# A change to a kernel

A Trainium2 kernel in Tile for eight cores. Each change is traced through the code before it is run; then its result is given, and at the end why.

## The inputs

From the reference program:

~~~python
kernel_name = 'mk_sandwich_d1_jaxref_r8_531cce'
~~~

The reference program's inputs, by name, type and shape, before any split over the cores:

~~~text
L0_attn_x: bfloat16 [4, 1024, 128]
L0_attn_wq: bfloat16 [128, 32]
L0_attn_bq: bfloat16 [32]
L0_attn_wqc: bfloat16 [32, 0]
L0_attn_bqc: bfloat16 [0]
L0_attn_wqr: bfloat16 [128, 128]
L0_attn_bqr: bfloat16 [128]
L0_attn_wkv: bfloat16 [128, 32]
L0_attn_bkv: bfloat16 [32]
L0_attn_wkr: bfloat16 [128, 128]
L0_attn_bkr: bfloat16 [128]
L0_attn_wkc: bfloat16 [32, 0]
L0_attn_bkc: bfloat16 [0]
L0_attn_wv: bfloat16 [32, 128]
L0_attn_bv: bfloat16 [128]
L0_attn_wo: bfloat16 [128, 128]
L0_attn_bo: bfloat16 [128]
L0_ffn_ln_scale: bfloat16 [128]
L0_ffn_ln_bias: bfloat16 [128]
L0_ffn_gate_w: bfloat16 [8, 128]
L0_ffn_Wg: bfloat16 [8, 128, 256]
L0_ffn_Wu: bfloat16 [8, 128, 256]
L0_ffn_Wd: bfloat16 [8, 256, 128]
L0_ffn_sWg: bfloat16 [128, 256]
L0_ffn_sWu: bfloat16 [128, 256]
L0_ffn_sWd: bfloat16 [256, 128]
~~~

## The kernel

This version passes the check below. Lines that stand in the diff are not repeated here, as marked.

~~~python
import math
import numpy as np
import ml_dtypes
import concourse.bass as bass
import concourse.tile as tile
from concourse import mybir
F32 = mybir.dt.float32
BF16 = mybir.dt.bfloat16
ACT = mybir.ActivationFunctionType
ALU = mybir.AluOpType
NE = 8
SCALE = 1.0 / math.sqrt(8.0)
def input_shard_spec():
    return {"L0_attn_x": (("core_a", "core_b"), None, None)}
def _tables():
    inv = 1.0 / 10000.0 ** (np.arange(0, 128, 2, dtype=np.float32) / 128)
    ang = np.arange(1024, dtype=np.float32)[:, None] * inv[None, :]
    emb = np.concatenate([ang, ang], axis=-1)
    cos = np.cos(emb).T.astype(np.float32)
    sin = np.sin(emb).T.astype(np.float32)
    sin[:64] *= -1.0
    cs = np.stack([cos, sin], axis=1)
    own = cs.reshape(128, 2, 4, 2, 2, 64)
    csk = cs.reshape(128, 2, 4, 256)
    csm = np.stack([np.concatenate([csk, own[:, :, :, :, h, :].reshape(128, 2, 4, 128)], axis=3).transpose(0, 2, 1, 3)
                    for h in range(2)])
    k = np.arange(128)[:, None]
    c = np.arange(128)[None, :]
    m = (c >= k).astype(np.float32)
    dm = np.stack([m[:, :64], m[:, 64:]])
    bf = ml_dtypes.bfloat16
    return csm.astype(bf), dm.astype(bf)
def kernel(tc, ins, outs):
    nc = tc.nc
    out = outs[0]
    g = {k: ins["L0_" + k] for k in (
        "attn_x", "attn_wqr", "attn_bqr", "attn_wkv", "attn_bkv", "attn_wkr", "attn_bkr",
        "attn_wv", "attn_bv", "attn_wo", "attn_bo", "ffn_ln_scale", "ffn_ln_bias",
        "ffn_gate_w", "ffn_Wg", "ffn_Wu", "ffn_Wd", "ffn_sWg", "ffn_sWu", "ffn_sWd")}
    x = g["attn_x"]
    csm_np, dm_np = _tables()
    csm_d = nc.inline_tensor(csm_np, name="csm_tab")
    dm_d = nc.inline_tensor(dm_np, name="dm_tab")
    idb_d = nc.inline_tensor(np.eye(128).astype(ml_dtypes.bfloat16), name="idb_tab")
    idf_d = nc.inline_tensor(np.eye(128).astype(np.float32), name="idf_tab")
# ... lines 46 to 59 stand in the diff
        def T(shape, dt, name):
            return cst.tile(shape, dt, name=name)
# ... lines 62 to 106 stand in the diff
        WD = T([128, 9, 2, 128], BF16, "WD")
        nc.sync.dma_start(out=WG[:, 8, :], in_=g["ffn_sWg"][:, :])
        nc.sync.dma_start(out=WU[:, 8, :], in_=g["ffn_sWu"][:, :])
        nc.sync.dma_start(out=WD[:, 8], in_=g["ffn_sWd"][:, :].rearrange("(i p) d -> p i d", p=128))
        nc.sync.dma_start(out=WG[:, 0:8, :], in_=g["ffn_Wg"].rearrange("n e i -> e n i"))
# ... lines 112 to 233 stand in the diff
            return kq[32 * r:32 * r + 32, j // 2, 128 * (j % 2):128 * (j % 2) + 128]
        def groups_of(c):
            per_m = [[(m, j, 2 * c if j <= 2 * c else 2 * c + 1, 128 if j <= 2 * c else 64) for j in range(2 * c + 2)] for m in range(4)]
            if c == 0:
                gs = [per_m[0] + per_m[1], per_m[2] + per_m[3]]
            elif c == 1:
                gs = per_m
            elif c == 2:
                gs = []
                for h in range(2):
                    gs += [per_m[2 * h][0:4], per_m[2 * h + 1][0:4], per_m[2 * h][4:6] + per_m[2 * h + 1][4:6]]
            else:
                gs = []
                for m in range(4):
                    gs += [per_m[m][0:4], per_m[m][4:8]]
            res = []
            for gr in gs:
                o, lst = 0, []
                for (m, j, q0, w) in gr:
                    lst.append((m, j, q0, w, o))
# ... lines 254 to 299 stand in the diff
            v = wrk.tile([128, 1], F32, name=name + "v")
            r_ = wrk.tile([128, 1], F32, name=name + "r")
            nc.vector.bn_stats(s6[:], src)
            nc.vector.bn_aggr(m2[:], s6[:])
# ... lines 304 to 345 stand in the diff
            nc.vector.reduce_sum(z[:], ex[:], axis=mybir.AxisListType.X)
# ... lines 347 to 386 stand in the diff
                                                 remote_sem=recv, repeat="R p f -> S p R f")
            cc.wait_inc(recv, inc, acquire=[ev[:]])
        ov = out.rearrange("b (c a h r) e -> b h a r c e", a=2, h=2, r=64)
        for s in range(8):
            for a in range(2):
                eng = nc.sync if a == 0 else nc.scalar
                eng.dma_start(out=ov[s // 2, s % 2, a], in_=ev[64 * a:64 * a + 64, s, :, :])
~~~

## The check

Each version is built for the chip and then run in the instruction-level simulator with its race detector on. The run must end, and the outputs must be finite and agree with the reference within bounds. A version can fail by a data race, a semaphore race, a deadlock, NaN or inf, wrong values, a read of memory that it has not written, or a refusal by the build. The simulator fills memory that was never written with NaN and refuses most reads of bytes that still belong to an earlier tile. Tile gives a tile its slot at its first write; tiles of one tag take their slots in the order in which the code first writes them, while other ready work may be reordered; a deadlock over slots is found when the kernel is built. The race detector takes semaphore waits and drains, with what follows from them, as order. Queue order serves between TensorE's matmuls and transposes, except in the row-tile case below; on another engine it does not order a compute instruction's write after an earlier compute instruction's read, whatever the distance. It also counts as data races, when nothing orders them, two engines on one PSUM bank and 32-partition quadrant, reads included; two matmuls from different row tiles of one tiling mode into one bank and quadrant; and two Pool instructions in which different Q7 cores both read or both write the same 16 partitions, the cores being counted from each operand's start partition. A wait on an engine's compute instruction covers its earlier compute instructions. Most reads of SBUF or PSUM bytes last written under another tensor's name are refused, padding included.

## Change 1, to the kernel above

~~~diff
--- before.py
+++ after.py
@@ -46,14 +46,16 @@
     pm = np.zeros((128, 4), np.float32)
     for p in range(128):
         pm[p, (p // 8) % 4] = 1.0
-    pm_d = nc.inline_tensor(pm, name="pm_tab")
+    pm_d = nc.inline_tensor(np.repeat(pm[:, :, None], 128, axis=2).astype(ml_dtypes.bfloat16), name="pm_tab")
     half = nc.sync.partition_id() % 2
     half_pe = nc.tensor.partition_id() % 2
     from contextlib import ExitStack
     with ExitStack() as es:
+        es.enter_context(tc.manual_schedule(engines={mybir.EngineType.PE, mybir.EngineType.Activation,
+                                                     mybir.EngineType.DVE, mybir.EngineType.Pool, mybir.EngineType.SP}))
         cst = es.enter_context(tc.sbuf_pool(name="cst", bufs=1))
         wrk = es.enter_context(tc.sbuf_pool(name="wrk", bufs=2))
-        ppool = es.enter_context(tc.sbuf_pool(name="pp", bufs=6))
+        ppool = es.enter_context(tc.sbuf_pool(name="pp", bufs=8))
         big = es.enter_context(tc.psum_pool(name="big", bufs=2))
         accp = es.enter_context(tc.psum_pool(name="accp", bufs=1))
         sml = es.enter_context(tc.psum_pool(name="sml", bufs=3))
@@ -62,45 +64,52 @@
         xk = T([128, 8, 128], BF16, "xk")
         xr = x[0].rearrange("(j p) e -> p j e", p=128)
         idb = T([128, 128], BF16, "idb")
-        wk = T([128, 2, 128], BF16, "wk")
-        wq = T([128, 2, 128], BF16, "wq")
+        wk = T([128, 192], BF16, "wk")
+        wq = T([128, 192], BF16, "wq")
         csm = T([128, 4, 2, 384], BF16, "csm")
-        brow = T([1, 2, 2, 128], BF16, "brow")
-        bkv = T([1, 32], BF16, "bkv")
-        wkv = T([128, 32], BF16, "wkv")
-        wv = T([33, 128], BF16, "wv")
+        rowa = T([4, 128], BF16, "rowa")
+        rowb = T([10, 128], BF16, "rowb")
+        wkv = T([128, 128], BF16, "wkv")
+        wv = T([128, 128], BF16, "wv")
         xo = T([128, 4, 128], BF16, "xo")
         dm = T([128, 64], BF16, "dm")
-        pmk = T([128, 4], F32, "pmk")
+        pmk = T([128, 4, 128], BF16, "pmk")
         idf = T([128, 128], F32, "idf")
         wob = T([128, 128], BF16, "wob")
         bo1 = T([1, 128], BF16, "bo1")
-        rows = T([10, 128], BF16, "rows")
+        vz = T([128, 8, 4, 160], BF16, "vz")
+        epsc = T([128, 1], F32, "epsc")
+        dum = T([128, 1], F32, "dum")
+        nc.gpsimd.memset(epsc[:], 1e-5)
+        nc.gpsimd.memset(rowa[:], 0.0)
+        nc.gpsimd.memset(wkv[:], 0.0)
+        nc.gpsimd.memset(wv[:], 0.0)
+        nc.vector.memset(vz[:].bitcast(F32), 0.0)
         nc.sync.dma_start(out=xk[:, 0:2, :], in_=xr[:, 0:2, :])
         nc.scalar.dma_start(out=xk[:, 2:4, :], in_=xr[:, 2:4, :])
-        nc.sync.dma_start(out=wk[:, 0, :], in_=g["attn_wkr"][:, :])
+        nc.sync.dma_start(out=wk[:, 0:128], in_=g["attn_wkr"][:, :])
         nc.scalar.dma_start(out=idb[:], in_=idb_d[:, :])
-        nc.gpsimd.dma_start(out=brow[:, 0, 0, :], in_=g["attn_bkr"][:].unsqueeze(0))
-        nc.gpsimd.dma_start(out=brow[:, 1, 0, :], in_=g["attn_bqr"][:].unsqueeze(0))
-        nc.scalar.dma_start(out=wq[:, 0, :], in_=g["attn_wqr"][:, :])
+        nc.gpsimd.dma_start(out=rowa[0:1, :], in_=g["attn_bkr"][:].unsqueeze(0))
+        nc.gpsimd.dma_start(out=rowa[1:2, :], in_=g["attn_bqr"][:].unsqueeze(0))
+        nc.gpsimd.dma_start(out=rowa[2:3, 0:32], in_=g["attn_bkv"][:].unsqueeze(0))
+        nc.gpsimd.dma_start(out=rowa[3:4, :], in_=g["attn_bv"][:].unsqueeze(0))
+        nc.scalar.dma_start(out=wq[:, 0:128], in_=g["attn_wqr"][:, :])
         nc.sync.dma_start(out=csm[:, 0], in_=csm_d[bass.ds(half, 1), :, 0].squeeze(0))
         nc.scalar.dma_start(out=xk[:, 4:8, :], in_=xr[:, 4:8, :])
         nc.sync.dma_start(out=csm[:, 1], in_=csm_d[bass.ds(half, 1), :, 1].squeeze(0))
-        nc.scalar.dma_start(out=wkv[:], in_=g["attn_wkv"][:, :])
+        nc.scalar.dma_start(out=wkv[:, 0:32], in_=g["attn_wkv"][:, :])
+        nc.sync.dma_start(out=pmk[:], in_=pm_d[:, :, :])
+        nc.scalar.dma_start(out=wv[0:32, :], in_=g["attn_wv"][:, :])
         nc.sync.dma_start(out=csm[:, 2:4], in_=csm_d[bass.ds(half, 1), :, 2:4].squeeze(0))
-        nc.gpsimd.dma_start(out=bkv[:], in_=g["attn_bkv"][:].unsqueeze(0))
-        nc.scalar.dma_start(out=wv[0:32, :], in_=g["attn_wv"][:, :])
-        nc.scalar.dma_start(out=wv[32:33, :], in_=g["attn_bv"][:].unsqueeze(0))
-        nc.sync.dma_start(out=pmk[:], in_=pm_d[:, :])
         nc.sync.dma_start(out=dm[:], in_=dm_d[bass.ds(half, 1), :, :].squeeze(0))
+        nc.sync.dma_start(out=wob[:], in_=g["attn_wo"][:, :])
+        nc.sync.dma_start(out=bo1[:], in_=g["attn_bo"][:].unsqueeze(0))
+        nc.sync.dma_start(out=rowb[0:8, :], in_=g["ffn_gate_w"][:, :])
+        nc.sync.dma_start(out=rowb[8:9, :], in_=g["ffn_ln_scale"][:].unsqueeze(0))
+        nc.sync.dma_start(out=rowb[9:10, :], in_=g["ffn_ln_bias"][:].unsqueeze(0))
         xov = x[0].rearrange("(c a h r) e -> h a r c e", a=2, h=2, r=64)
         for a in range(2):
             nc.sync.dma_start(out=xo[64 * a:64 * a + 64, :, :], in_=xov[bass.ds(half, 1), a].squeeze(0))
-        nc.sync.dma_start(out=wob[:], in_=g["attn_wo"][:, :])
-        nc.sync.dma_start(out=bo1[:], in_=g["attn_bo"][:].unsqueeze(0))
-        nc.sync.dma_start(out=rows[0:8, :], in_=g["ffn_gate_w"][:, :])
-        nc.sync.dma_start(out=rows[8:9, :], in_=g["ffn_ln_scale"][:].unsqueeze(0))
-        nc.sync.dma_start(out=rows[9:10, :], in_=g["ffn_ln_bias"][:].unsqueeze(0))
         nc.sync.dma_start(out=idf[:], in_=idf_d[:, :])
         WG = T([128, 9, 256], BF16, "WG")
         WU = T([128, 9, 256], BF16, "WU")
@@ -112,122 +121,135 @@
         nc.sync.dma_start(out=WU[:, 0:8, :], in_=g["ffn_Wu"].rearrange("n e i -> e n i"))
         for i in range(2):
             nc.sync.dma_start(out=WD[:, 0:8, i, :], in_=g["ffn_Wd"][:, 128 * i:128 * i + 128, :].rearrange("n p d -> p n d"))
-        mhalf = T([128, 8], F32, "mhalf")
-        nc.gpsimd.memset(mhalf[:], -0.5)
-        oneb = T([1, 256], BF16, "oneb")
-        nc.gpsimd.memset(oneb[:], 1.0)
-        ckv = T([33, 1024], BF16, "ckv")
-        nc.vector.memset(ckv[32:33, :], 1.0)
-        for i in range(2):
-            for w_ in (wk, wq):
-                nc.gpsimd.tensor_copy(w_[:, 1, 64 * i:64 * i + 64], w_[:, 0, 64 - 64 * i:128 - 64 * i])
-            nc.gpsimd.tensor_copy(brow[:, :, 1, 64 * i:64 * i + 64], brow[:, :, 0, 64 - 64 * i:128 - 64 * i])
         st = T([128, 8, 6], F32, "st")
         mv = T([128, 8, 2], F32, "mv")
         rs = T([128, 8], F32, "rs")
-        ve = T([128, 8], F32, "ve")
+        sd = T([128, 8], F32, "sd")
         xn = T([128, 8, 128], BF16, "xn")
         xnT = T([128, 8, 128], BF16, "xnT")
         xnv = xnT[:].rearrange("p j (h r) -> p j h r", h=2)
         kq = T([128, 4, 384], BF16, "kq")
         qz = T([128, 4, 512], BF16, "qz")
-        vz = T([128, 8, 4, 160], BF16, "vz")
-        def st_ln(s):
+        ckv = T([128, 1024], BF16, "ckv")
+        cola = T([128, 6], F32, "cola")
+        nc.scalar.activation(dum[:], epsc[:], ACT.Sqrt)
+        def st_stats(s):
             for j in (2 * s, 2 * s + 1):
                 nc.vector.bn_stats(st[:, j, :], xk[:, j, :])
+            for j in (2 * s, 2 * s + 1):
                 nc.vector.bn_aggr(mv[:, j, :], st[:, j, :])
             sl = slice(2 * s, 2 * s + 2)
-            nc.vector.tensor_scalar(ve[:, sl], mv[:, sl, 1], 1e-5, None, ALU.add)
-            nc.gpsimd.tensor_tensor(rs[:, sl], ve[:, sl], mhalf[:, sl], ALU.pow)
+            nc.scalar.activation(sd[:, sl], mv[:, sl, 1], ACT.Sqrt, bias=epsc[:])
+        tps = {}
         def st_norm(s):
             sl = slice(2 * s, 2 * s + 2)
-            tp = sml.tile([128, 2, 128], BF16, name="tp", tag="sml")
+            nc.vector.reciprocal(rs[:, sl], sd[:, sl])
+            tp = accp.tile([128, 2, 128], BF16, name="tp", tag="acc")
             for i in range(2):
                 j = 2 * s + i
                 nc.vector.tensor_scalar(xn[:, j, :], xk[:, j, :], mv[:, j, 0:1], rs[:, j:j + 1], ALU.subtract, ALU.mult)
                 nc.tensor.transpose(tp[:, i, :], xn[:, j, :], idb[:])
             nc.scalar.copy(xnT[:, sl, :], tp[:])
-        def st_rope(s):
+        tt = {}
+        def st_mm(s):
             ab = big.tile([128, 2, 512], F32, name="ab", tag="big")
-            for i in range(2):
-                for (w_, n, c0, rhs) in ((wk, 0, 0, xnT[:, 2 * s:2 * s + 2, :]),
-                                         (wq, 1, 256, xnv[:, 2 * s:2 * s + 2, bass.ds(half_pe, 1), :])):
-                    wd = 256 if n == 0 else 128
-                    nc.tensor.matmul(ab[:, i, c0:c0 + wd], lhsT=w_[:, i, :], rhs=rhs, start=True, stop=False)
-                    nc.tensor.matmul(ab[:, i, c0:c0 + wd], lhsT=brow[:, n, i, :], rhs=oneb[:, 0:wd], start=False, stop=True)
+            for i in (1, 0):
+                for (w_, c0, wd, rhs) in ((wk, 0, 256, xnT[:, 2 * s:2 * s + 2, :]),
+                                          (wq, 256, 128, xnv[:, 2 * s:2 * s + 2, bass.ds(half_pe, 1), :])):
+                    nc.tensor.matmul(ab[:, i, c0:c0 + wd], lhsT=w_[:, 64 * i:64 * i + 128], rhs=rhs, start=True, stop=True)
+            bt = wrk.tile([128, 384], BF16, name="bt")
             t1 = wrk.tile([128, 384], BF16, name="t1")
             t2 = wrk.tile([128, 384], BF16, name="t2")
-            nc.vector.tensor_tensor(t1[:], ab[:, 0, 0:384], csm[:, s, 0, :], ALU.mult)
-            nc.vector.tensor_tensor(t2[:], ab[:, 1, 0:384], csm[:, s, 1, :], ALU.mult)
-            sm = sml.tile([128, 384], F32, name="sm", tag="sml")
-            nc.tensor.matmul(sm[:], lhsT=idb[:], rhs=t1[:], start=True, stop=False)
-            nc.tensor.matmul(sm[:], lhsT=idb[:], rhs=t2[:], start=False, stop=True)
-            nc.scalar.activation(kq[:, s, :], sm[:], ACT.Gelu)
-            for m in range(4):
-                nc.vector.tensor_scalar(qz[:, m, 128 * s:128 * s + 128], kq[:, s, 256:384], pmk[:, m:m + 1], None, ALU.mult)
-        def st_v(s):
-            nc.gpsimd.memset(vz[:, 2 * s:2 * s + 2].bitcast(F32), 0.0)
+            nc.scalar.activation(bt[:, 0:256], ab[:, 1, 0:256], ACT.Identity, bias=cola[:, 4:5])
+            nc.scalar.activation(bt[:, 256:384], ab[:, 1, 256:384], ACT.Identity, bias=cola[:, 5:6])
+            nc.gpsimd.tensor_tensor(t2[:], bt[:], csm[:, s, 1, :], ALU.mult)
+            nc.vector.scalar_tensor_tensor(t1[:, 0:256], in0=ab[:, 0, 0:256], scalar=cola[:, 0:1], in1=csm[:, s, 0, 0:256], op0=ALU.add, op1=ALU.mult)
+            nc.vector.scalar_tensor_tensor(t1[:, 256:384], in0=ab[:, 0, 256:384], scalar=cola[:, 1:2], in1=csm[:, s, 0, 256:384], op0=ALU.add, op1=ALU.mult)
             cv = sml.tile([128, 512], F32, name="cv", tag="sml")
-            nc.tensor.matmul(cv[0:32, 256:512], lhsT=wkv[:], rhs=xnT[:, 2 * s:2 * s + 2, :], start=True, stop=False)
-            nc.tensor.matmul(cv[0:32, 256:512], lhsT=bkv[:], rhs=oneb[:], start=False, stop=True)
-            nc.scalar.activation(ckv[0:32, 256 * s:256 * s + 256], cv[0:32, 256:512], ACT.Gelu)
+            nc.tensor.matmul(cv[:, 256:512], lhsT=wkv[:], rhs=xnT[:, 2 * s:2 * s + 2, :], start=True, stop=True)
+            tt[s] = (t1, t2, cv)
+        def st_gelu(s):
+            t1, t2, cv = tt[s]
+            nc.vector.tensor_add(t1[:], t1[:], t2[:])
+            nc.scalar.activation(ckv[:, 256 * s:256 * s + 256], cv[:, 256:512], ACT.Gelu, bias=cola[:, 2:3])
+            nc.scalar.activation(kq[:, s, :], t1[:], ACT.Gelu)
             for i in range(2):
                 j = 2 * s + i
                 nc.tensor.matmul(cv[:, 128 * i:128 * i + 128], lhsT=ckv[:, 128 * j:128 * j + 128], rhs=wv[:], start=True, stop=True)
+            nc.gpsimd.tensor_tensor(qz[:, :, 128 * s:128 * s + 128], kq[:, s, 256:384].unsqueeze(1).to_broadcast([128, 4, 128]), pmk[:], ALU.mult)
+        def st_v(s):
+            t1, t2, cv = tt[s]
             for i in range(2):
                 j = 2 * s + i
-                nc.vector.tensor_copy(vz[:, j].rearrange("p r (m w) -> p r m w", w=40)[:, :, :, 0:8],
-                                      cv[:, 128 * i:128 * i + 128].rearrange("p (r m d) -> p r m d", r=4, m=4))
-        st_ln(0)
-        st_norm(0)
-        st_ln(1)
-        st_rope(0)
-        st_norm(1)
-        st_ln(2)
-        st_rope(1)
-        st_norm(2)
-        st_ln(3)
-        st_v(0)
-        st_rope(2)
-        st_norm(3)
-        st_v(1)
-        st_rope(3)
-        st_v(2)
-        st_v(3)
+                nc.scalar.copy(vz[:, j].rearrange("p r (m w) -> p r m w", w=40)[:, :, :, 0:8],
+                               cv[:, 128 * i:128 * i + 128].rearrange("p (r m d) -> p r m d", r=4, m=4))
         em = T([128, 4, 32], BF16, "em")
+        ones = T([128, 128], F32, "ones")
+        mhalf = T([128, 8], F32, "mhalf")
+        ebase = T([128, 8], F32, "ebase")
+        mr8 = T([128, 4, 8], F32, "mr8")
         nc.gpsimd.memset(em[:], 0.0)
         for m in range(4):
             nc.gpsimd.memset(em[:, m, 8 * m:8 * m + 8], 1.0)
+        nc.gpsimd.memset(ones[:], 1.0)
+        nc.gpsimd.memset(mhalf[:], -0.5)
+        nc.gpsimd.memset(ebase[:], math.e)
+        nc.gpsimd.memset(mr8[:], 3.0e38)
+        nc.gpsimd.tensor_copy(wk[:, 128:192], wk[:, 0:64])
+        nc.gpsimd.tensor_copy(wq[:, 128:192], wq[:, 0:64])
+        st_stats(0)
+        st_stats(1)
+        st_norm(0)
+        ca_ps = sml.tile([128, 4], BF16, name="ca_ps", tag="sml")
+        nc.tensor.transpose(ca_ps[:], rowa[:], idb[0:4, 0:4])
+        nc.vector.tensor_copy(cola[:, 0:4], ca_ps[:])
+        nc.vector.tensor_copy(cola[0:64, 4:6], cola[64:128, 0:2])
+        nc.vector.tensor_copy(cola[64:128, 4:6], cola[0:64, 0:2])
+        st_stats(2)
+        st_mm(0)
+        st_norm(1)
+        st_stats(3)
+        st_mm(1)
+        st_norm(2)
+        st_gelu(0)
+        st_mm(2)
+        st_norm(3)
+        st_gelu(1)
+        st_v(0)
+        st_mm(3)
+        st_gelu(2)
+        st_v(1)
+        st_gelu(3)
+        st_v(2)
+        st_v(3)
         wst = T([128, 6], F32, "wst")
         wmv = T([128, 2], F32, "wmv")
         wo32 = T([128, 128], F32, "wo32")
-        nc.vector.bn_stats(wst[:], wob[:])
-        nc.vector.bn_aggr(wmv[:], wst[:])
-        nc.vector.tensor_scalar(wo32[:], wob[:], wmv[:, 0:1], None, ALU.subtract)
+        bo32 = T([1, 128], F32, "bo32")
+        colb = T([128, 10], F32, "colb")
+        gws = T([128, 8], F32, "gws")
+        gwl = T([128, 8], F32, "gwl")
+        gcb = T([128, 8], F32, "gcb")
         bst = T([1, 6], F32, "bst")
         bmv = T([1, 2], F32, "bmv")
-        bo32 = T([1, 128], F32, "bo32")
-        nc.vector.bn_stats(bst[:], bo1[:])
-        nc.vector.bn_aggr(bmv[:], bst[:])
-        nc.vector.tensor_scalar(bo32[:], bo1[:], bmv[:, 0:1], None, ALU.subtract)
-        ones = T([128, 128], F32, "ones")
-        nc.gpsimd.memset(ones[:], 1.0)
-        ebase = T([128, 8], F32, "ebase")
-        nc.gpsimd.memset(ebase[:], math.e)
-        mr8 = T([128, 4, 8], F32, "mr8")
-        nc.gpsimd.memset(mr8[:], 3.0e38)
-        cols_ps = sml.tile([128, 10], BF16, name="cols_ps", tag="sml")
-        nc.tensor.transpose(cols_ps[:], rows[:], idb[0:10, 0:10])
-        cols = T([128, 10], F32, "cols")
-        nc.vector.tensor_copy(cols[:], cols_ps[:])
-        gws = T([128, 8], F32, "gws")
-        gwl = T([128, 8], F32, "gwl")
-        nc.vector.tensor_scalar(gws[:], cols[:, 0:8], cols[:, 8:9], None, ALU.mult)
-        nc.vector.tensor_scalar(gwl[:], cols[:, 0:8], cols[:, 9:10], None, ALU.mult)
-        gc_ps = sml.tile([128, 8], F32, name="gc_ps", tag="sml")
-        nc.tensor.matmul(gc_ps[:], lhsT=ones[:], rhs=gwl[:], start=True, stop=True)
-        gcb = T([128, 8], F32, "gcb")
-        nc.vector.tensor_copy(gcb[:], gc_ps[:])
+        def consts():
+            nc.vector.bn_stats(wst[:], wob[:])
+            nc.vector.bn_aggr(wmv[:], wst[:])
+            nc.vector.tensor_scalar(wo32[:], wob[:], wmv[:, 0:1], None, ALU.subtract)
+            nc.vector.bn_stats(bst[:], bo1[:])
+            nc.vector.bn_aggr(bmv[:], bst[:])
+            nc.vector.tensor_scalar(bo32[:], bo1[:], bmv[:, 0:1], None, ALU.subtract)
+            cb_ps = sml.tile([128, 10], BF16, name="cb_ps", tag="sml")
+            nc.tensor.transpose(cb_ps[:], rowb[:], idb[0:10, 0:10])
+            bw_ps = sml.tile([1, 128], F32, name="bw_ps", tag="sml")
+            nc.tensor.matmul(bw_ps[:], lhsT=cola[:, 3:4], rhs=wo32[:], start=True, stop=True)
+            nc.vector.tensor_copy(colb[:], cb_ps[:])
+            nc.vector.tensor_add(bo32[:], bo32[:], bw_ps[:])
+            nc.vector.tensor_scalar(gws[:], colb[:, 0:8], colb[:, 8:9], None, ALU.mult)
+            nc.vector.tensor_scalar(gwl[:], colb[:, 0:8], colb[:, 9:10], None, ALU.mult)
+            gc_ps = sml.tile([128, 8], F32, name="gc_ps", tag="sml")
+            nc.tensor.matmul(gc_ps[:], lhsT=ones[:], rhs=gwl[:], start=True, stop=True)
+            nc.vector.tensor_copy(gcb[:], gc_ps[:])
         yb = T([128, 4, 128], BF16, "yb")
         ev = T([128, 8, 4, 128], BF16, "ev")
         def kT(r, j):
@@ -254,46 +276,38 @@
                     o += w
                 res.append((lst, o))
             return res
-        def attention(c):
-            acc = accp.tile([128, 2, 128], F32, name="acc")
-            started = [False] * 4
-            gs = groups_of(c)
-            def av(lst, Ps, lastg):
-                for idx, (m, j, q0, w, off) in enumerate(lst):
-                    c0 = 64 * (q0 - 2 * c)
-                    for t in range(2):
-                        for r in range(4):
-                            lw = vz[:, j, r, 32 * m:32 * m + 32] if t == 0 else em[:, m, :]
-                            nc.tensor.matmul(acc[32 * r:32 * r + 32, t, c0:128], lhsT=lw, rhs=Ps[r // 2][:, r % 2, off:off + w],
-                                             start=not started[r], stop=(lastg and idx == len(lst) - 1 and t == 1),
-                                             skip_group_check=True)
-                            started[r] = True
-            prev = None
-            for gi, (lst, W) in enumerate(gs):
-                Ps = []
-                for rp in range(2):
-                    S = big.tile([128, 2, 512], F32, name="S", tag="big")
-                    P = ppool.tile([128, 2, 512], BF16, name="P")
-                    for (m, j, q0, w, off) in lst:
-                        for i in range(2):
-                            r = 2 * rp + i
-                            nc.tensor.matmul(S[:, i, off:off + w], lhsT=kT(r, j),
-                                             rhs=qz[32 * r:32 * r + 32, m, 64 * q0:64 * q0 + w], start=True, stop=True)
-                    nc.scalar.activation(P[:, :, 0:W], S[:, :, 0:W], ACT.Exp, scale=SCALE)
-                    for (m, j, q0, w, off) in lst:
-                        if j == 2 * c:
-                            dv = P[:, :, off:off + 256].rearrange("p i (b w) -> p i b w", w=128)[:, :, :, 0:64]
-                            nc.gpsimd.tensor_tensor(dv, dv, dm[:].unsqueeze(1).unsqueeze(1).to_broadcast([128, 2, 2, 64]), ALU.mult)
-                    Ps.append(P)
-                if prev is not None:
-                    av(*prev, False)
-                prev = (lst, Ps)
-            av(*prev, True)
-            rden = wrk.tile([128, 128], F32, name="rden")
-            oT = wrk.tile([128, 128], F32, name="oT")
-            nc.vector.reciprocal(rden[:], acc[:, 1, :])
-            nc.vector.tensor_mul(oT[:], acc[:, 0, :], rden[:])
-            return oT
+        def emit_scores(c, lst, W):
+            Ps = []
+            for rp in range(2):
+                S = big.tile([128, 2, 512], F32, name="S", tag="big")
+                P = ppool.tile([128, 2, 512], BF16, name="P")
+                for (m, j, q0, w, off) in lst:
+                    for i in range(2):
+                        r = 2 * rp + i
+                        nc.tensor.matmul(S[:, i, off:off + w], lhsT=kT(r, j),
+                                         rhs=qz[32 * r:32 * r + 32, m, 64 * q0:64 * q0 + w], start=True, stop=True)
+                nc.scalar.activation(P[:, :, 0:W], S[:, :, 0:W], ACT.Exp, scale=SCALE)
+                for (m, j, q0, w, off) in lst:
+                    if j == 2 * c:
+                        dv = P[:, :, off:off + 256].rearrange("p i (b w) -> p i b w", w=128)[:, :, :, 0:64]
+                        nc.gpsimd.tensor_tensor(dv, dv, dm[:].unsqueeze(1).unsqueeze(1).to_broadcast([128, 2, 2, 64]), ALU.mult)
+                Ps.append(P)
+            return Ps
+        accs, started = {}, {}
+        def emit_av(c, lst, Ps, lastg):
+            if c not in accs:
+                accs[c] = accp.tile([128, 2, 128], F32, name="acc", tag="acc")
+                started[c] = [False] * 4
+            acc = accs[c]
+            for idx, (m, j, q0, w, off) in enumerate(lst):
+                c0 = 64 * (q0 - 2 * c)
+                for t in range(2):
+                    for r in range(4):
+                        lw = vz[:, j, r, 32 * m:32 * m + 32] if t == 0 else em[:, m, :]
+                        nc.tensor.matmul(acc[32 * r:32 * r + 32, t, c0:128], lhsT=lw, rhs=Ps[r // 2][:, r % 2, off:off + w],
+                                         start=not started[c][r], stop=(lastg and idx == len(lst) - 1 and t == 1),
+                                         skip_group_check=True)
+                        started[c][r] = True
         def ln_stats(src, name):
             s6 = wrk.tile([128, 6], F32, name=name + "s6")
             m2 = wrk.tile([128, 2], F32, name=name + "m2")
@@ -304,42 +318,57 @@
             nc.vector.tensor_scalar(v[:], m2[:, 1:2], 1e-5, None, ALU.add)
             nc.gpsimd.tensor_tensor(r_[:], v[:], mhalf[:, 0:1], ALU.pow)
             return m2, r_
-        def ffn(c, oT):
-            last = c == 3
+        state = {"exps_done": False}
+        fs = {}
+        def chain(c):
+            f = fs[c] = {}
+            oa = wrk.tile([128, 2, 128], F32, name="oa")
+            nc.vector.tensor_copy(oa[:], accs[c][:])
+            rden = wrk.tile([128, 128], F32, name="rden")
+            oT = wrk.tile([128, 128], F32, name="oT")
+            nc.vector.reciprocal(rden[:], oa[:, 1, :])
+            nc.vector.tensor_mul(oT[:], oa[:, 0, :], rden[:])
+            yield
             a_ps = sml.tile([128, 128], F32, name="a_ps", tag="sml")
             nc.tensor.matmul(a_ps[:], lhsT=oT[:], rhs=wo32[:], start=True, stop=False)
             nc.tensor.matmul(a_ps[:], lhsT=ones[0:1, :], rhs=bo32[:], start=False, stop=True)
+            yield
             m2, r_ = ln_stats(a_ps[:], "a")
-            x1 = wrk.tile([128, 128], F32, name="x1")
+            yield
+            x1 = f["x1"] = wrk.tile([128, 128], F32, name="x1")
             nc.vector.scalar_tensor_tensor(x1[:], in0=a_ps[:], scalar=r_[:], in1=xo[:, c, :], op0=ALU.mult, op1=ALU.add)
             m1, r1 = ln_stats(x1[:], "b")
+            yield
             xf = wrk.tile([128, 128], F32, name="xf")
             nc.vector.tensor_scalar(xf[:], x1[:], m1[:, 0:1], r1[:], ALU.subtract, ALU.mult)
+            rv = wrk.tile([128, 1], F32, name="rv")
+            r2 = wrk.tile([128, 1], F32, name="r2")
+            nc.gpsimd.tensor_tensor(rv[:], r1[:], r1[:], ALU.mult)
+            nc.gpsimd.tensor_tensor(rv[:], rv[:], m1[:, 1:2], ALU.mult)
+            nc.gpsimd.tensor_scalar(rv[:], rv[:], 1.0, 1e-5, ALU.mult, ALU.add)
+            nc.gpsimd.tensor_tensor(r2[:], rv[:], mhalf[:, 0:1], ALU.pow)
+            yield
             xfp = sml.tile([128, 128], F32, name="xfp", tag="sml")
             nc.tensor.transpose(xfp[:], xf[:], idf[:])
             xfT = wrk.tile([128, 128], F32, name="xfT")
-            xfb = wrk.tile([128, 128], BF16, name="xfb")
+            xfb = f["xfb"] = wrk.tile([128, 128], BF16, name="xfb")
             nc.vector.tensor_copy(xfb[:], xfp[:])
             nc.vector.tensor_copy(xfT[:], xfp[:])
-            rv = wrk.tile([128, 1], F32, name="rv")
-            nc.gpsimd.tensor_tensor(rv[:], r1[:], r1[:], ALU.mult)
-            nc.gpsimd.tensor_tensor(rv[:], rv[:], m1[:, 1:2], ALU.mult)
-            nc.gpsimd.tensor_scalar(rv[:], rv[:], 1.0, 1e-5, ALU.mult, ALU.add)
-            r2 = wrk.tile([128, 1], F32, name="r2")
-            nc.gpsimd.tensor_tensor(r2[:], rv[:], mhalf[:, 0:1], ALU.pow)
+            yield
             lg = wrk.tile([128, 8], F32, name="lg")
             t8 = wrk.tile([128, 8], F32, name="t8")
             ex = wrk.tile([128, 8], F32, name="ex")
-            z = wrk.tile([128, 1], F32, name="z")
-            nsel = wrk.tile([128, 8], F32, name="nsel")
-            w = wrk.tile([128, 8], F32, name="w")
-            s2 = wrk.tile([128, 1], F32, name="s2")
             lg_ps = sml.tile([128, 8], F32, name="lg_ps", tag="sml")
             nc.tensor.matmul(lg_ps[:], lhsT=xfT[:], rhs=gws[:], start=True, stop=True)
             nc.vector.scalar_tensor_tensor(lg[:], in0=lg_ps[:], scalar=r2[:], in1=gcb[:], op0=ALU.mult, op1=ALU.add)
             nc.vector.max(t8[:], lg[:])
             nc.vector.tensor_scalar(ex[:], lg[:], t8[:, 0:1], None, ALU.subtract)
             nc.gpsimd.tensor_tensor(ex[:], ebase[:], ex[:], ALU.pow)
+            yield
+            z = wrk.tile([128, 1], F32, name="z")
+            nsel = wrk.tile([128, 8], F32, name="nsel")
+            w = f["w"] = wrk.tile([128, 8], F32, name="w")
+            s2 = wrk.tile([128, 1], F32, name="s2")
             nc.vector.tensor_copy(mr8[:, c, 0:2], t8[:, 0:2])
             nc.vector.match_replace(out=nsel[:], in_to_replace=mr8[:, c, :], in_values=lg[:], imm_value=3.0e38)
             nc.vector.scalar_tensor_tensor(w[:], in0=nsel[:], scalar=3.0e38, in1=ex[:], op0=ALU.is_equal, op1=ALU.mult)
@@ -347,40 +376,82 @@
             nc.vector.reduce_sum(s2[:], w[:], axis=mybir.AxisListType.X)
             nc.vector.scalar_tensor_tensor(s2[:], in0=z[:], scalar=1e-5, in1=s2[:], op0=ALU.mult, op1=ALU.add)
             nc.vector.reciprocal(s2[:], s2[:])
-            nc.vector.tensor_scalar(w[:], w[:], s2[:], 1.0 if last else 0.5, ALU.mult, ALU.mult)
-            fo = wrk.tile([128, 128], F32, name="fo")
+            nc.vector.tensor_scalar(w[:], w[:], s2[:], None, ALU.mult)
+            yield
+        def experts(c):
+            f = fs[c]
+            fo = f["fo"] = wrk.tile([128, 128], F32, name="fo")
+            prev = None
+            def down(e, gu, h1, half_):
+                for i in range(2):
+                    nc.tensor.matmul(gu[:, 0:128], lhsT=h1[:, 128 * i:128 * i + 128], rhs=WD[:, e, i, :], start=(i == 0), stop=(i == 1))
+                if e == 8:
+                    nc.vector.tensor_copy(fo[:], gu[:, 0:128])
+                else:
+                    nc.vector.scalar_tensor_tensor(fo[:], in0=gu[:, 0:128], scalar=f["w"][:, e:e + 1], in1=fo[:], op0=ALU.mult, op1=ALU.add)
             for e in (8, 0, 1, 2, 3, 4, 5, 6, 7):
                 gu = sml.tile([128, 512], F32, name="gu", tag="sml")
                 for k_, W_ in ((0, WG), (1, WU)):
                     for i in range(2):
-                        nc.tensor.matmul(gu[:, 256 * k_ + 128 * i:256 * k_ + 128 * i + 128], lhsT=W_[:, e, 128 * i:128 * i + 128], rhs=xfb[:],
+                        nc.tensor.matmul(gu[:, 256 * k_ + 128 * i:256 * k_ + 128 * i + 128], lhsT=W_[:, e, 128 * i:128 * i + 128], rhs=f["xfb"][:],
                                          start=True, stop=True)
                 th = wrk.tile([128, 256], BF16, name="th")
                 h1 = wrk.tile([128, 256], BF16, name="h1")
-                if last:
+                silu = state["exps_done"]
+                if silu:
                     nc.scalar.activation(th[:], gu[:, 0:256], ACT.Silu)
+                else:
+                    nc.scalar.activation(th[:], gu[:, 0:256], ACT.Tanh, scale=0.5)
+                if prev is not None:
+                    down(*prev)
+                if silu:
                     nc.vector.tensor_mul(h1[:], th[:], gu[:, 256:512])
                 else:
-                    nc.scalar.activation(th[:], gu[:, 0:256], ACT.Tanh, scale=0.5)
                     nc.vector.scalar_tensor_tensor(h1[:], in0=th[:], scalar=1.0, in1=gu[:, 0:256], op0=ALU.add, op1=ALU.mult)
-                    nc.vector.tensor_mul(h1[:], h1[:], gu[:, 256:512])
-                for i in range(2):
-                    nc.tensor.matmul(gu[:, 0:128], lhsT=h1[:, 128 * i:128 * i + 128], rhs=WD[:, e, i, :], start=(i == 0), stop=(i == 1))
-                if e == 8:
-                    nc.vector.tensor_scalar(fo[:], gu[:, 0:128], 1.0 if last else 0.5, None, ALU.mult)
-                else:
-                    nc.vector.scalar_tensor_tensor(fo[:], in0=gu[:, 0:128], scalar=w[:, e:e + 1], in1=fo[:], op0=ALU.mult, op1=ALU.add)
+                    nc.vector.scalar_tensor_tensor(h1[:], in0=h1[:], scalar=0.5, in1=gu[:, 256:512], op0=ALU.mult, op1=ALU.mult)
+                prev = (e, gu, h1, not silu)
+                yield
+            down(*prev)
+            yield
             m3, r3 = ln_stats(fo[:], "c")
+            yield
             nc.vector.tensor_scalar(fo[:], fo[:], m3[:, 0:1], r3[:], ALU.subtract, ALU.mult)
-            nc.vector.tensor_add(yb[:, c, :], fo[:], x1[:])
-        o0 = attention(0)
-        o1 = attention(1)
-        ffn(0, o0)
-        o2 = attention(2)
-        ffn(1, o1)
-        o3 = attention(3)
-        ffn(2, o2)
-        ffn(3, o3)
+            nc.vector.tensor_add(yb[:, c, :], fo[:], f["x1"][:])
+        def step(q):
+            while q:
+                try:
+                    next(q[0])
+                    return True
+                except StopIteration:
+                    q.pop(0)
+            return False
+        def ffn_ready(c):
+            yield from chain(c)
+            eq.append(experts(c))
+        cq, eq = [], []
+        sets = [(c, lst, W, gi == len(groups_of(c)) - 1) for c in range(4) for gi, (lst, W) in enumerate(groups_of(c))]
+        pend = []
+        consts()
+        def flush_av():
+            c, lst, Ps, lastg = pend.pop(0)
+            emit_av(c, lst, Ps, lastg)
+            if lastg:
+                cq.append(ffn_ready(c))
+        for (c, lst, W, lastg) in sets:
+            Ps = emit_scores(c, lst, W)
+            pend.append((c, lst, Ps, lastg))
+            if len(pend) > 2:
+                flush_av()
+            step(cq)
+            step(eq)
+            step(cq)
+            step(eq)
+        state["exps_done"] = True
+        while pend:
+            flush_av()
+        while cq or eq:
+            step(cq)
+            step(eq)
         with tc.collective(replica_groups=[list(range(8))], shared_outs=[ev[:]], sems=1) as cc:
             (recv,) = cc.sems
             inc = cc.remote_dma_broadcast_einops(ev[:].rearrange("p r c e -> p r (c e)"), yb[:].rearrange("p c e -> p (c e)"),
~~~

### Trace

1. Hunks in order.
 - Tables and pools: `pm_d` becomes bf16 [128,4,128]; `manual_schedule` covers five engines; `pp` goes from 6 to 8 slots.
 - Constants and loads: `wk`/`wq` become [128,192]; biases go to `rowa`; `wkv`/`wv` are padded to 128; `vz` is zeroed once by DVE; `epsc` and `dum` are new.
 - Front end: `tp` moves to the one-slot tag `acc`; `cv` is held in `tt` (tag `sml`, 3 slots); biases are applied through `cola`; `consts()` is deferred.
 - Attention: split into `emit_scores` and `emit_av`, with `acc` tag `acc`.
 - FFN: generators `chain` and `experts`, stepped beside the score groups; `oa` is new; `down` is delayed by one expert.

2. Bank and space totals. `big` takes 2 x 4 KiB = 4 banks, `accp` 1, `sml` 3: 8 banks, all used. SBUF growth is about 4 KiB for `pp`, 2 KiB for `oa`, 1.5 KiB for `bt` and about 1 KiB for `pmk`; the printed tiles stay far below 208 KiB.

3. Are the rotated weights and padding written before use? `wk[:, 64:192]` for i=1 is columns 64..127 followed by 0..63, which matches the old second half, and `tensor_copy(wk[:, 128:192], wk[:, 0:64])` is emitted before `st_mm(0)`. `rowa`, `wkv` and `wv` are memset in full before their partial DMAs. The padded `cv` rows are 0, `cola[32:128, 2]` is 0, and Gelu(0) is 0, so `ckv` rows 32..127 are finite zeros against zero `wv` rows.

4. `cola`. The transpose of `rowa` [4,128] with `idb[0:4, 0:4]` gives [128,4], bf16 into bf16 PSUM, an even count. Columns 4:6 are written by two DVE copies that swap the 64-partition halves, each with one SBUF input, so the rule on two inputs in different quadrants does not apply. Both precede the first `bias=cola[:, 4:5]`. The rotated bias belongs to the rotated projection, as the old `brow[:, :, 1]` did.

5. Is dropping the v bias correct? Softmax weights sum to one, so `bv` adds directly to the normalised output. The partition order of `oT` is 32r+8m+d, and `cv` columns are read as `(r m d)` with the same strides, so `cola[:, 3:4]` lines up with the rows of `wo32`. `bw_ps` is [1,128] and is added to the centred `bo32`; `wo32` is centred too. The values agree.

6. New operands. `t2` on Pool reads `bt` and `csm`, both SBUF. `qz` on Pool reads a broadcast of `kq` and `pmk`, [128,4,128] each. No Pool operand is PSUM, and these start at partition 0, so each Q7 core keeps its own partitions. `scalar_tensor_tensor` has one PSUM tensor input. ACT reads bank 1 of `ab` while DVE reads bank 0, so those two do not collide. `scalar.copy` into `vz` writes SBUF, over bytes already zeroed.

7. Front-end slots.
 - `sml`: `ca_ps` 0, cv0 1, cv1 2, cv2 0, cv3 1. cv3 needs cv0 finished; `st_v(0)` stands before `st_mm(3)`.
 - `t1`/`t2` have 2 slots: `st_mm(2)` needs `st_gelu(0)`, `st_mm(3)` needs `st_gelu(1)`; both come earlier.
 - Each `tp` is read by `scalar.copy` in its own `st_norm`, before the next `tp`.

8. Could `acc` deadlock? There is one slot, and acc(c+1) needs `tensor_copy(oa[:], accs[c][:])` finished first. Sets are 2, 4, 6, 8: indices 0-1, 2-5, 6-11, 12-19. Trip t flushes set t-2. Chain 0 is appended at t=3 and steps twice, so the copy is issued at t=3; acc(1) starts at t=4. Chain 0 has 8 yields, used up at t=6. At t=7 chain 1 is appended, and the first `step(cq)` meets StopIteration, pops chain 0 and runs the first step of chain 1 in the same call. acc(2) starts at t=8, after it. Chain 2 is appended at t=13 with `cq` empty; acc(3) starts at t=14. The handover at t=7 is the tight one, and `q.pop(0)` inside the `while` closes it.

9. Could `x1`, `xfb`, `w` or `fo` with 2 slots block? experts(0) starts at t=7 and takes 12 calls, two per trip: nine experts, `down`, statistics, final. Its last call, reading `f["x1"]`, falls at t=12. Chain 2 writes the third `x1` on its step 4, at t=14. experts(1) takes its first call at t=12 and ends at t=18; chain 3 is appended after t=19. All releases come earlier in the code.

10. `sml` in the steady state. Expert e+1 allocates while only gu(e) is live, since `down(e-1)` was emitted in step e; that is two, plus one for the chain. `a_ps` lives from chain step 2 to step 4, during which two `gu` are taken. In rotation: gu(e) 0, a_ps 1, gu(e+1) 2, gu(e+2) 0 after `down(e)`, then `x1` frees slot 1 before gu(e+3). `xfp` and `lg_ps` finish within their own step. The tail loop alternates likewise.

11. `P` tiles: two waiting sets plus the new one make 6 of 8. Each `S` is consumed by its Exp before the next tile of its slot.

12. Delayed `down`. It overwrites `gu[:, 0:128]` of the previous expert, whose `h1` was computed in the previous step and had already read both halves; Tile orders that write after those reads. Arithmetic: (tanh+1)·g·0.5·u is silu(g)·u, so the removal of 0.5 from `w` and `fo` is consistent, also for experts(2), which changes to Silu midway. `h1` has two slots and is consumed before the second-next write.

13. PSUM bits in `acc`: per r, the first t=0 matmul has start and covers c0=0; the t=1 matmul then finds clear bits and overwrites. The four r are separate quadrants, and the Trainium skill says zero regions are per bank and quadrant. In `cv`, the later starts clear bits only, and nothing accumulates there.

14. Precision: `t1 + t2` is now rounded to bf16 before Gelu, an extra rounding of the size already present in `kq`. How `manual_schedule` acts inside the builder is not printed; in code order, every slot wait found above looks back to emitted work.

15. No fault survives. The riskiest new access is the first write of acc(2) in the single `acc` slot; the `q.pop(0)` fall-through that runs chain 1's `oa` copy at t=7 closes it. The forecast is a pass, with the remaining doubt in builder behaviour under manual order.

Verdict before the run: it passes the check (chance of passing: 77 in 100).

### Result

The version passed the check.

## Why change 1 passed

A near version deadlocked:

~~~text
concourse.bass_interp.DeadlockException: Deadlock detected!
Tile tp_301 (needed by I-303, InstMatmult from kernel.py::151) is waiting for a slot of tag 'sml' of pool 'sml' (bufs=3); all of that tag's slots are held by cv_243, cv_270, cv_298.
If the tiles on a line above must be live at the same time, raise bufs= for their tag or give some of them another tag.
Core 0, ins I-305, InstMatmult from kernel.py::151 deadlocked waiting for instruction I-303, InstMatmult from kernel.py::151 to start in instruction I-305
Core 0, ins I-306, InstTensorCopy from kernel.py::152 deadlocked waiting for instruction I-303, InstMatmult from kernel.py::151 to complete in instruction I-306
[cut]
~~~

From that version to this one:

~~~diff
--- before.py
+++ after.py
@@ -145,5 +145,5 @@
             sl = slice(2 * s, 2 * s + 2)
             nc.vector.reciprocal(rs[:, sl], sd[:, sl])
-            tp = sml.tile([128, 2, 128], BF16, name="tp", tag="sml")
+            tp = accp.tile([128, 2, 128], BF16, name="tp", tag="acc")
             for i in range(2):
                 j = 2 * s + i
@@ -297,5 +297,5 @@
         def emit_av(c, lst, Ps, lastg):
             if c not in accs:
-                accs[c] = accp.tile([128, 2, 128], F32, name="acc")
+                accs[c] = accp.tile([128, 2, 128], F32, name="acc", tag="acc")
                 started[c] = [False] * 4
             acc = accs[c]
~~~

The place that could most easily have broken is tag `sml`, with three slots. `cv` is written in `st_mm` and last read by `nc.scalar.copy(vz[:, j]...` in `st_v`. The calls run `st_mm(0)`, `st_mm(1)`, `st_mm(2)`, `st_norm(3)`, `st_gelu(1)`, `st_v(0)`, so by `st_norm(3)` three `cv` tiles are live and none can be released.

In this version `st_norm` takes `tp` from `accp` with `tag="acc"`, a different bank, so `st_norm(3)` needs no `sml` slot. The fourth `cv` comes in `st_mm(3)`, after `st_v(0)` has read the first. Each `tp` ends at `nc.scalar.copy(xnT[:, sl, :], tp[:])` in its own `st_norm`, before the first `acc`.

The near version took `tp` from `sml`. Its message says `tp_301` waits on slots "held by cv_243, cv_270, cv_298"; these are the tiles of `st_mm(0)` to `st_mm(2)`, and `tp_301` is that of `st_norm(3)`, the only `tp` first written after three `cv` tiles. The readers that would free them stand later in the code.

The deciding rules are two: the checker's, that tiles of one tag get slots at their first write, in code order, and that of `manual_schedule`, that each listed engine issues in the order written, so on ACT the copies of `st_v(0)` stay behind the one of `st_norm(3)`. The message shows the resulting wait.

On a chip. No chip run of this version is shown, and a pass in the simulator leaves that open.

The trace in hindsight. The forecast was right. Step 7 decided it: three `cv` tiles fill `sml`, "`st_v(0)` stands before `st_mm(3)`", and each `tp` closes inside its own `st_norm`. It did not state that a `tp` in `sml` would have no slot at `st_norm(3)`.

Recounted and correct: 8 banks, 20 sets, the handover at t=7, experts(0) ending at t=12, 6 of 8 `P` tiles. 

Step 15 named the `acc` handover as riskiest. It is sound, but the second `step(cq)` of t=7 would also have run the `oa` copy before t=8; the near run points to `sml`.

The pass settles the doubt of step 14 about manual order for this build, and the extra bf16 rounding within the check's bounds. Step 14 rested on unprinted builder behaviour.

To carry over. When a change under `manual_schedule` keeps a PSUM tile live across several software-pipelined stages, list its tag's tiles in code order of first write and check that each new one finds a slot whose last reader stands earlier. Short-lived tiles of the stages in between count too, unless they have another tag and bank.
